# A change to a kernel

A Trainium2 kernel in Tile for eight cores. Each change is traced through the code before it is run; then its result is given, and at the end why.

## The inputs

From the reference program:

~~~python
kernel_name = 'mk_decoder_preln_d1_seqx_r4_9e4102'
~~~

The reference program's inputs, by name, type and shape, before any split over the cores:

~~~text
x: bfloat16 [4, 512, 512]
ctx_2048: bfloat16 [4, 512, 512]
L0_attn_W_qkv: bfloat16 [8192, 512]
L0_attn_W_z: bfloat16 [4096, 512]
L0_attn_W_b: bfloat16 [32, 512]
L0_attn_W_a: bfloat16 [32, 512]
L0_attn_conv_w: bfloat16 [8192, 1, 4]
L0_attn_dt_bias: bfloat16 [32]
L0_attn_A_log: bfloat16 [32]
L0_attn_norm_w: bfloat16 [128]
L0_attn_W_out: bfloat16 [512, 4096]
L0_ffn_w1: bfloat16 [2048, 512]
L0_ffn_w2: bfloat16 [512, 2048]
~~~

## The kernel

This version passes the check below. Parts that the changes do not touch are left out, as marked.

~~~python
import concourse.bass as bass
from concourse import mybir
F32 = mybir.dt.float32
BF = mybir.dt.bfloat16
F16 = mybir.dt.float16
I32 = mybir.dt.int32
ET = mybir.EngineType
AF = mybir.ActivationFunctionType
ALU = mybir.AluOpType
AX = mybir.AxisListType
PSUM = bass.MemoryType.PSUM
DRAM = bass.MemoryType.DRAM
GRP = [list(range(8))]
def input_shard_spec():
    bt = ("core_a", "core_b")
    al = ("core_a", "core_b", "hbm")
    return {
        "x": (bt, None, None),
        "ctx_2048": (bt, None, None),
        "L0_attn_W_z": ("hbm", None),
        "L0_attn_W_b": ("hbm", None),
        "L0_attn_W_a": ("hbm", None),
# ... lines 23 to 28 left out
DBG = None
def dump(nc, name, ap):
    if DBG is not None and name in DBG:
        nc.sync.dma_start(out=DBG[name][:], in_=ap)
def bc(ap, axis, n):
    u = ap.unsqueeze(axis)
    sh = list(u.shape)
    sh[axis] = n
    return u.broadcast_to(sh)
def kernel(tc, ins, outs):
# ... lines 39 to 44 left out
    V, A, P, G, S = nc.vector, nc.scalar, nc.tensor, nc.gpsimd, nc.sync
    from contextlib import ExitStack
    with ExitStack() as st:
        cst = st.enter_context(tc.tile_pool(name="cst", bufs=1))
        fx = st.enter_context(tc.tile_pool(name="fx", bufs=1))
        ov = st.enter_context(tc.tile_pool(name="ov", bufs=1))
        ps_pool = st.enter_context(tc.tile_pool(name="ps", bufs=8, space=PSUM))
        dr = st.enter_context(tc.tile_pool(name="dr", bufs=1, space=DRAM))
        def ps(shape, dt=F32):
            return ps_pool.tile(shape, dt, tag="ps", name="ps")
# ... lines 55 to 61 left out
        xt = ov.tile([128, 4, 512], BF, name="xt", offset=0)
        for i in range(4):
            S.dma_start(out=xt[:, i, :], in_=x[0, i * 128:(i + 1) * 128, :])
        wabT = ov.tile([128, 4, 32], BF, name="wabT", offset=7168)
        S.dma_start_transpose(out=wabT[:, :, 0:16], in_=ins["L0_attn_W_a"][:, :])
        S.dma_start_transpose(out=wabT[:, :, 16:32], in_=ins["L0_attn_W_b"][:, :])
        def wpiece(src):
            t = ov.tile([128, 4, 512], BF, name="wst", tag="wst", bufs=4, offset=7680)
            S.dma_start_transpose(out=t[:], in_=src)
            return t
# ... lines 72 to 76 left out
        def need(i):
            if i < 12 and i not in pieces:
                pieces[i] = wpiece(wsrc[i])
        vecs = cst.tile([1, 32], BF, name="vecs")
        S.dma_start(out=vecs[:, 0:16], in_=ins["L0_attn_dt_bias"][:].unsqueeze(0))
        S.dma_start(out=vecs[:, 16:32], in_=ins["L0_attn_A_log"][:].unsqueeze(0))
        cwn = ov.tile([32, 512], BF, name="cwn", offset=6144)
        cwf = cw[:, :, :].rearrange("(r c) o k -> r (c o k)", c=128)
        S.dma_start(out=cwn[0:8, :], in_=cwf[bass.ds(shalf * 8, 8), :])
        S.dma_start(out=cwn[8:16, :], in_=cwf[bass.ds(shalf * 8 + 16, 8), :])
        S.dma_start(out=cwn[16:32, :], in_=cwf[bass.ds(shalf * 16 + 32, 16), :])
        need(0)
        nwc = cst.tile([128, 1], BF, name="nwc")
        S.dma_start(out=nwc[:], in_=ins["L0_attn_norm_w"][:].unsqueeze(1))
        need(1)
        w1, w2 = ins["L0_ffn_w1"], ins["L0_ffn_w2"]
        w1n = ov.tile([128, 2, 512], BF, name="w1n", offset=83712)
        S.dma_start(out=w1n[:], in_=w1[:, :].rearrange("(a p) f -> p a f", p=128))
        w2n = ov.tile([64, 2048], BF, name="w2n", offset=85760)
        S.dma_start(out=w2n[:], in_=w2[:, :])
        need(2)
        need(3)
        WoT = fx.tile([128, 16, 512], BF, name="WoT")
        S.dma_start_transpose(out=WoT[:], in_=Wo[:, :])
        ident = cst.tile([128, 128], BF, name="ident")
        G.memset(ident[:], 0.0)
        G.affine_select(out=ident[:], in_=ident[:], compare_op=ALU.not_equal, fill=1.0, base=0,
                        pattern=[[-1, 128]], channel_multiplier=1)
        nhalf = cst.tile([128, 4], F32, name="nhalf")
        G.memset(nhalf[:], -0.5)
        istk = cst.tile([128, 64], BF, name="istk")
# ... lines 108 to 111 left out
        istk2 = cst.tile([128, 64], BF, name="istk2")
        G.tensor_scalar(istk2[:], istk[:], 2.0, None, op0=ALU.mult)
        u128 = cst.tile([128, 128], F32, name="u128")
# ... lines 115 to 117 left out
        onesf = cst.tile([128, 128], F32, name="onesf")
        G.memset(onesf[:], 1.0)
        strict = cst.tile([128, 128], BF, name="strict")
# ... lines 121 to 123 left out
        low = cst.tile([128, 128], BF, name="low")
# ... lines 125 to 127 left out
        sel = cst.tile([80, 16], BF, name="sel")
# ... lines 129 to 132 left out
        ones = cst.tile([128, 128], BF, name="ones")
        G.memset(ones[:], 1.0)
        small = st.enter_context(tc.tile_pool(name="small", bufs=4))
        def ln_stats(src_list, n):
            mv = small.tile([128, 4, 2], F32, name="mv")
            for i, s_ in enumerate(src_list):
                bs = small.tile([128, V.BN_STATS_DIM], F32, name="bs")
                V.bn_stats(bs[:], s_)
                V.bn_aggr(mv[:, i, :], bs[:])
            ve = small.tile([128, 4], F32, name="ve")
            V.tensor_scalar(ve[:, 0:n], mv[:, 0:n, 1], 1e-5, None, op0=ALU.add)
            rs = small.tile([128, 4], F32, name="rs")
            G.tensor_tensor(rs[:, 0:n], ve[:, 0:n], nhalf[:, 0:n], op=ALU.pow)
            return mv, rs
        def rsqrt_steps(dst, src, np_, n, pool, its):
            xh = pool.tile([128, n], F32, name="rqx", bufs=1)
            t = pool.tile([128, n], F32, name="rqt", bufs=1)
            V.tensor_scalar(dst.bitcast(I32), src.bitcast(I32), -0.5, 1597463007.0, op0=ALU.mult, op1=ALU.add)
            V.tensor_scalar(xh[0:np_, :], src, -0.5, None, op0=ALU.mult)
            for _ in range(its):
                V.tensor_tensor(t[0:np_, :], dst, dst, op=ALU.mult)
                V.tensor_tensor(t[0:np_, :], t[0:np_, :], xh[0:np_, :], op=ALU.mult)
                yield
                V.scalar_tensor_tensor(dst, t[0:np_, :], 1.5, dst, op0=ALU.add, op1=ALU.mult)
            yield
        hT = ov.tile([128, 4, 512], BF, name="hT", offset=24064)
        mv, rs = ln_stats([xt[:, i, :] for i in range(4)], 4)
        for i in range(4):
            xn = ov.tile([128, 512], BF, name="xn", tag="xn", bufs=2, offset=4096)
            V.tensor_scalar(xn[:], xt[:, i, :], mv[:, i, 0:1], rs[:, i:i + 1], op0=ALU.subtract, op1=ALU.mult)
            pt = ps([128, 4, 128], BF)
            for k in range(4):
                P.transpose(pt[:, k, :], xn[:, k * 128:(k + 1) * 128], ident[:])
            A.activation(hT[:, :, i * 128:(i + 1) * 128], pt[:], AF.Copy)
        pcw = ps([128, 4, 32], BF)
        for k in range(4):
            P.transpose(pcw[:, k, :], cwn[:, k::4], ident[0:32, 0:32])
        wcol = cst.tile([128, 4, 32], BF, name="wcol")
        V.tensor_copy(wcol[:], pcw[:])
        g = cst.tile([128, 64], F32, name="g")
        lnb = cst.tile([128, 64], F32, name="lnb")
        Gc = cst.tile([128, 2, 64], F32, name="Gc")
        ghl = cst.tile([80, 512], BF, name="ghl")
        G.memset(ghl[:], 0.0)
        eg = cst.tile([128, 64], F32, name="eg")
        egc = cst.tile([128, 64], F32, name="egc")
        gsl = cst.tile([128, 64], F32, name="gsl")
        ksl = cst.tile([128, 64], F32, name="ksl")
        kse = cst.tile([128, 64], F32, name="kse")
        Db = fx.tile([128, 4, 16, 128], BF, name="Db")
        dtm = ov.tile([128, 2, 4, 4, 128], F32, name="dtm", offset=98304)
        def gates():
# ... lines 185 to 191 left out
            vbc = cst.tile([128, 32], F32, name="vbc")
            V.tensor_copy(vbc[:, 0:16], pvec[:, 0:16])
            A.activation(vbc[:, 16:32], pvec[:, 16:32], AF.Exp)
            gx = ov.tile([128, 4, 32], F32, name="gx", offset=93952)
            V.tensor_tensor(gx[:, :, 0:16], pab[:, :, 0:16], bc(vbc[:, 0:16], 1, 4), op=ALU.add)
            V.tensor_scalar(gx[:, :, 16:32], pab[:, :, 16:32], -1.0, None, op0=ALU.mult)
            ga = ov.tile([128, 4, 32], F32, name="ga", offset=94464)
# ... lines 199 to 202 left out
            spl = ov.tile([128, 4, 32], F32, name="spl", offset=94976)
            V.scalar_tensor_tensor(spl[:], gx[:], 0.0, ga[:], op0=ALU.max, op1=ALU.add)
            V.scalar_tensor_tensor(g[:].rearrange("p (a h) -> p a h", a=4), spl[:, :, 0:16], -1.0,
                                   bc(vbc[:, 16:32], 1, 4), op0=ALU.mult, op1=ALU.mult)
# ... lines 207 to 216 left out
            gt32 = ov.tile([16, 512], F32, name="gt32", offset=78592)
            V.tensor_copy(gt32[:], pGT[:])
            V.tensor_copy(ghl[0:16, :], gt32[:])
            gr1 = ov.tile([16, 512], F32, name="gr1", offset=80640)
            V.tensor_tensor(gr1[:], gt32[:], ghl[0:16, :], op=ALU.subtract)
            gm16 = ov.tile([16, 512], BF, name="gm16", offset=82688)
# ... lines 223 to 230 left out
        def decay(tt):
            for q in range(4):
                pd = ps([128, 4, 128])
                P.matmul(pd[:], lhsT=ident[:], rhs=bc(low[:], 1, 4), start=True, stop=False)
                for hi in range(4):
                    h = q * 4 + hi
                    P.matmul(pd[:, hi, :], lhsT=sel[:, h:h + 1].broadcast_to([80, 128]),
                             rhs=ghl[:, tt * 128:tt * 128 + 128], start=False, stop=(hi == 3))
                c0 = tt * 16 + q * 4
                V.tensor_tensor(dtm[:, tt % 2, q, :, :], pd[:], bc(gsl[:, c0:c0 + 4], 2, 128), op=ALU.subtract)
                yield
        def decay_exps(pr_):
            for t_ in (2 * pr_, 2 * pr_ + 1):
                for hf in range(2):
                    A.activation(Db[:, t_, hf * 8:hf * 8 + 8, :].rearrange("p (a h) t -> p a h t", a=2),
                                 dtm[:, t_ % 2, 2 * hf:2 * hf + 2, :, :], AF.Exp)
        def gate_exps():
            A.activation(eg[:], Gc[:, 0, :], AF.Exp)
            A.activation(egc[:], Gc[:, 1, :], AF.Exp)
            A.activation(kse[:], ksl[:], AF.Exp)
        pay = ov.tile([128, 2048], BF, name="pay", offset=38912)
        pdr = dr.tile([128, 2048], BF, name="pdr")
        wdr = dr.tile([8, 128, 2048], BF, name="wdr")
        def quant(src, np_, n, sc, aoff, toff):
            sm = small.tile([128, 1], F32, name="qsm")
            V.tensor_reduce(sm[0:np_, :], src, axis=AX.X, op=ALU.add, apply_absolute_value=True)
            V.tensor_scalar(sc, sm[0:np_, :], 1.0 / n, 1e-5, op0=ALU.mult, op1=ALU.max)
            th = small.tile([128, 2], F32, name="qth")
            V.tensor_scalar(th[0:np_, 0:1], sc, 0.5, None, op0=ALU.mult)
            V.tensor_scalar(th[0:np_, 1:2], sc, -0.5, None, op0=ALU.mult)
            a = ov.tile([128, n], BF, name="qa%d" % aoff, offset=aoff)
            V.tensor_scalar(a[0:np_, :], src, th[0:np_, 1:2], None, op0=ALU.is_lt)
            t = ov.tile([128, n], BF, name="qt%d" % toff, offset=toff)
# ... lines 264 to 266 left out
        def wquant():
            for a_ in range(2):
                sc = small.tile([128, 1], F32, name="wsc")
                t = quant(w1n[:, a_, :], 128, 512, sc[:], 89856 + a_ * 2048, 90880 + a_ * 2048)
                yield
                yield
                pt = ps([128, 4, 128], BF)
                for k in range(4):
                    P.transpose(pt[:, k, :], t[:, k * 128:(k + 1) * 128], ident[:])
                A.activation(pay[:, 0:1024].rearrange("p (k c) -> p k c", k=4)[:, :, a_ * 128:(a_ + 1) * 128], pt[:], AF.Copy)
                yield
            sc2 = small.tile([128, 1], F32, name="wsc2")
# ... lines 279 to 282 left out
            for kg in range(4):
                pt = ps([128, 4, 64], BF)
                for kk in range(4):
                    k = kg * 4 + kk
                    P.transpose(pt[:, kk, :], t2[0:64, k * 128:(k + 1) * 128], ident[0:64, 0:64])
                A.activation(pay[:, 1024 + kg * 256:1024 + (kg + 1) * 256].rearrange("p (k c) -> p k c", k=4), pt[:], AF.Copy)
                yield
            S.dma_start(out=pdr[:], in_=pay[:])
            V.tensor_scalar(WoT[:].rearrange("p a b -> p (a b)"), WoT[:].rearrange("p a b -> p (a b)"), nwc[:], None,
                            op0=ALU.mult)
        kq = fx.tile([128, 8, 4, 256], BF, name="kq")
        vtok = fx.tile([128, 4, 16, 128], BF, name="vtok")
        def kk(j, tt):
            return kq[:, j, tt, 0:128]
        def qq(j, tt):
            return kq[:, j, tt, 128:256]
        kqp = [None, None]
        def pre_units(i, c, ct, res, dve_dg):
            w = pieces[i]
            pp = ps([128, 512])
            for k in range(4):
                P.matmul(pp[:], lhsT=w[:, k, c * 128:(c + 1) * 128], rhs=hT[:, k, :], start=(k == 0), stop=(k == 3))
            pre = ov.tile([128, 516], BF, name="pre", tag="pre", bufs=4, offset=28160)
            G.memset(pre[:, 0:4], 0.0)
            A.activation(pre[:, 4:516], pp[:], AF.Copy)
            dg = ov.tile([128, 4, 128], BF, name="dg", tag="dg", bufs=4, offset=34816)
            (V if dve_dg else G).tensor_tensor(dg[:], bc(ident[:], 1, 4), bc(wcol[:, :, ct], 2, 128), op=ALU.mult)
            res.append((pre, dg))
            yield
        def conv_qk(pre, dg, j, isk, sqs):
            pc = ps([128, 512])
            for k in range(4):
                P.matmul(pc[:], lhsT=dg[:, k, :], rhs=pre[:, k + 1:k + 513], start=(k == 0), stop=(k == 3))
            dst = kq[:, j, :, 0:128] if isk else kq[:, j, :, 128:256]
            A.activation(dst, pc[:].rearrange("p (a b) -> p a b", a=4), AF.Silu)
            sq = ov.tile([128, 4, 128], BF, name="sq", tag="sq", bufs=2, offset=32768)
            G.tensor_tensor(sq[:], dst, dst, op=ALU.mult)
            sqs.append((sq, j, isk))
            yield
        def norm_qk(sq, j, isk):
            sqf = sq[:].rearrange("p a b -> p (a b)")
            for tt in range(4):
                P.matmul(kqp[0 if isk else 1][:, tt, j:j + 1], lhsT=sqf[:, tt * 128:(tt + 1) * 128], rhs=ones[:, 0:1],
                         start=True, stop=True)
        def qk_stream(isk):
            res, sqs = [], []
            for n in range(8):
                i = (0 if isk else 2) + n // 4
                need(i)
                yield from pre_units(i, n % 4, n + (8 if isk else 0), res, isk)
                if n % 4 == 3:
                    need(i + 4)
# ... lines 335 to 343 left out
        def v_stream():
            res = []
            def conv(h):
                pre, dg = res[h]
                pc = ps([128, 4, 128])
                for tt in range(4):
                    for k in range(4):
                        s0 = tt * 128 + k + 1
                        P.matmul(pc[:, tt, :], lhsT=pre[:, s0:s0 + 128], rhs=dg[:, k, :],
                                 start=(k == 0), stop=(k == 3))
                A.activation(vtok[:, :, h, :], pc[:], AF.Silu)
                yield
            for h in range(16):
# ... lines 357 to 365 left out
        def z_stream():
            szh[0] = ov.tile([128, 16, 512], BF, name="sz", offset=98304)
            for h in range(16):
                i = 8 + h // 4
                need(i)
                w = pieces[i]
                c = h % 4
                pp = ps([128, 512])
                for k in range(4):
                    P.matmul(pp[:], lhsT=w[:, k, c * 128:(c + 1) * 128], rhs=hT[:, k, :], start=(k == 0), stop=(k == 3))
                A.activation(szh[0][:, h, :], pp[:], AF.Silu)
                yield
        n2 = cst.tile([128, 32], F32, name="n2")
        n1 = cst.tile([128, 32], F32, name="n1")
        ka = cst.tile([128, 32], F32, name="ka")
        ks = cst.tile([128, 64], F32, name="ks")
        skn = cst.tile([128, 64], F32, name="skn")
        q2e = cst.tile([128, 32], F32, name="q2e")
        def knorms():
            k2c = cst.tile([128, 32], F32, name="k2c")
            V.tensor_scalar(k2c[:], kqp[0][:].rearrange("p a b -> p (a b)"), 1e-24, None, op0=ALU.max)
            for _ in rsqrt_steps(n1[:], k2c[:], 128, 32, cst, 3):
                pass
            V.tensor_tensor(n2[:], n1[:], n1[:], op=ALU.mult)
            V.tensor_tensor(ka[:], k2c[:], n1[:], op=ALU.mult)
        def kscales():
            def v3(t):
                return t.rearrange("p (b e) -> p b e", e=2)
            V.scalar_tensor_tensor(v3(skn[:]), v3(eg[:]), -1.0, bc(n1[:], 2, 2), op0=ALU.mult, op1=ALU.mult)
            V.tensor_tensor(v3(ks[:]), v3(kse[:]), bc(n2[:], 2, 2), op=ALU.mult)
        That = [fx.tile([128, 16, 128], BF, name="That%d" % i) for i in range(4)]
        PB = [slice(0, 64), slice(64, 128)]
        def zero_that():
            for t_ in range(4):
                G.memset(That[t_][64:128, :, 0:64], 0.0)
        def kqpart(tt):
            for jg in range(2):
                KQ = ov.tile([128, 4, 128], BF, name="KM", tag="KM", bufs=4, offset=74496)
                pk = ps([128, 4, 128])
                for jj in range(4):
                    j = jg * 4 + jj
                    P.matmul(pk[:, jj, :], lhsT=kk(j, tt), rhs=qq(j, tt), start=True, stop=True)
                c0 = tt * 8 + jg * 4
                V.tensor_tensor(KQ[:], pk[:], bc(n2[:, c0:c0 + 4], 2, 128), op=ALU.mult)
                d_ = Db[:, tt, jg * 8:jg * 8 + 8, :].rearrange("p (j e) t -> p j e t", e=2)
                V.tensor_tensor(d_, bc(KQ[:], 2, 2), d_, op=ALU.mult)
                yield
        def newton(tt, hh):
            h0 = hh * 8
            KM = ov.tile([128, 4, 128], BF, name="KM", tag="KM", bufs=4, offset=74496)
            pk = ps([128, 4, 128])
            for jj in range(4):
                j = hh * 4 + jj
                P.matmul(pk[:, jj, :], lhsT=kk(j, tt), rhs=kk(j, tt), start=True, stop=True)
            for jj in range(4):
                j = hh * 4 + jj
                V.scalar_tensor_tensor(KM[:, jj, :], pk[:, jj, :], n2[:, tt * 8 + j:tt * 8 + j + 1],
                                       strict[:], op0=ALU.mult, op1=ALU.mult)
            Ao = ov.tile([128, 8, 64], BF, name="Ao", tag="Ao", bufs=3, offset=56064)
            U12 = ov.tile([128, 8, 64], BF, name="U12", tag="U12", bufs=6, offset=47872)
            for dst, rows, c0 in ((Ao, PB[0], 0), (Ao, PB[1], 64), (U12, PB[0], 64)):
                V.tensor_tensor(dst[rows, :, :].rearrange("p (j e) t -> p j e t", e=2), bc(KM[rows, :, c0:c0 + 64], 2, 2),
                                Db[rows, tt, h0:h0 + 8, c0:c0 + 64].rearrange("p (j e) t -> p j e t", e=2), op=ALU.mult)
            R = ov.tile([128, 8, 64], BF, name="R", tag="R", bufs=6, offset=59136)
            V.tensor_tensor(R[:], bc(istk[:], 1, 8), Ao[:], op=ALU.subtract)
            yield
            pt = ps([128, 8, 64])
            for hi in range(8):
                for a in PB:
                    P.matmul(pt[a, hi, :], lhsT=Ao[a, hi, :], rhs=istk[a, :], start=True, stop=True)
            At = ov.tile([128, 8, 64], BF, name="At", tag="At", bufs=5, offset=65280)
            V.tensor_tensor(At[:], pt[:], bc(istk[:], 1, 8), op=ALU.add)
            yield
            for it in range(5):
# ... lines 440 to 443 left out
                Z = ov.tile([128, 8, 64], BF, name="Z", tag="Z", bufs=4, offset=70400)
# ... lines 445 to 450 left out
                if it == 4:
# ... lines 452 to 454 left out
                    RT = ov.tile([128, 8, 64], BF, name="RT", tag="RT", bufs=2, offset=54016)
                    A.activation(RT[0:64, :, :], pT[0:64, :, :], AF.Copy)
                R = ov.tile([128, 8, 64], BF, name="R", tag="R", bufs=6, offset=59136)
                A.activation(R[:], pr[:], AF.Copy)
                yield
            ka_ = bc(ka[:, tt * 8 + hh * 4:tt * 8 + hh * 4 + 4], 2, 2)
            for rows, c0 in ((PB[0], 0), (PB[1], 64)):
                G.tensor_tensor(That[tt][rows, h0:h0 + 8, c0:c0 + 64].rearrange("p (j e) t -> p j e t", e=2),
# ... lines 463 to 478 left out
        def prep(tt):
            Ks = ov.tile([128, 16, 128], BF, name="Ks", tag="Ks", bufs=2, offset=78592)
            Kst[tt] = Ks
            for jg in range(2):
                pk = ps([128, 4, 128])
                for jj in range(4):
                    P.matmul(pk[:, jj, :], lhsT=kk(jg * 4 + jj, tt), rhs=ident[:], start=True, stop=True)
                c0 = tt * 16 + jg * 8
                V.tensor_tensor(Ks[:, jg * 8:jg * 8 + 8, :].rearrange("p (j e) c -> p j e c", e=2),
                                bc(pk[:], 2, 2),
                                bc(ks[:, c0:c0 + 8].rearrange("p (j e) -> p j e", e=2), 3, 128), op=ALU.mult)
                yield
        def step(gen):
            try:
                next(gen)
                return True
            except StopIteration:
                return False
        def seq(*gs):
            for g_ in gs:
                yield from g_
        with tc.manual_schedule(engines={ET.PE, ET.Activation, ET.DVE, ET.Pool}):
            kqp[0] = ps([128, 4, 8])
            ga_, kk_ = seq(gates(), decay(0), decay(1)), qk_stream(True)
            step(ga_)
            step(kk_)
            step(kk_)
            zero_that()
            while True:
                a_ = step(ga_)
                b_ = step(kk_)
                b_ = step(kk_) or b_
                if not (a_ or b_):
                    break
            gate_exps()
# ... lines 514 to 517 left out
            def fill_c():
                yield from qk_stream(False)
                V.tensor_scalar(q2e[:], kqp[1][:].rearrange("p a b -> p (a b)"), 1e-24, 1e-6, op0=ALU.max, op1=ALU.mult)
                yield from v_stream()
                yield from z_stream()
            def side():
# ... lines 524 to 527 left out
                for t_ in (0, 1, 2):
                    while newt_done[t_] < 2:
                        yield
                    yield from kqpart(t_)
                    if t_ < 2:
                        yield from prep(t_)
                while newt_done[3] < 2:
                    yield
                yield from kqpart(3)
# ... lines 537 to 545 left out
            rnd, nxt = 0, 0
            while nxt < 8 or chains:
                if nxt < 8 and rnd >= 2.7 * nxt:
                    chains.append((nxt // 2, newton(nxt // 2, nxt % 2)))
                    nxt += 1
                for ch in list(chains):
                    if not step(ch[1]):
                        chains.remove(ch)
                        newt_done[ch[0]] += 1
# ... lines 555 to 559 left out
                rnd += 1
            while True:
                a_ = step(fill)
                b_ = step(wq)
                c_ = step(sd)
                if not (a_ or b_ or c_):
                    break
        sz = szh[0]
        dump(nc, "Db", Db[:])
        with tc.collective(replica_groups=GRP, shared_outs=[wdr[:]], sems=1) as cc:
            inc = cc.remote_dma_broadcast_einops(wdr[:], pdr[:], remote_sem=cc.sems[0], repeat="R p f -> S R p f")
            cc.wait_inc(cc.sems[0], inc, acquire=[wdr[:]], expected_ns=16000)
        wE = ov.tile([128, 8, 2048], BF, name="wE", offset=0)
        St = [ov.tile([128, 4, 128], BF, name="St%d" % i, offset=38912 + i * 1024) for i in range(4)]
        Sd = [ov.tile([128, 4, 128], BF, name="Sd%d" % i, offset=43008 + i * 1024) for i in range(4)]
        xnA = fx.tile([128, 512], BF, name="xnA")
        xnB = fx.tile([128, 512], BF, name="xnB")
        xns = [xnA, xnB]
        x2s = [ov.tile([128, 512], F32, name="x2_0", offset=73472), ov.tile([128, 512], F32, name="x2_1", offset=36864)]
        evd = [dr.tile([8, 64, 512], BF, name="evd%d" % i) for i in range(2)]
        x1s, cxs, vTs = [None] * 2, [None] * 4, [None] * 4
        def e_units(c, q, Es):
            E = ov.tile([128, 4, 128], BF, name="E", tag="E", bufs=6, offset=90880)
            Eq = None
            if c > 0:
# ... lines 585 to 590 left out
                Eq = ov.tile([128, 4, 128], BF, name="Eq", tag="Eq", bufs=4, offset=86784)
# ... lines 592 to 595 left out
                for hi in range(4):
                    A.activation(Eq[:, hi, :], pk[:, hi, :], AF.Copy, scale=eg[:, c0 + hi:c0 + hi + 1])
            Es.append((E, Eq))
        def d_units(c, q, Es):
            E = Es[q][0]
            pq = ps([128, 4, 128])
            for hi in range(4):
                h = q * 4 + hi
                P.matmul(pq[:, hi, :], lhsT=That[c][:, h, :], rhs=vtok[:, c, h, :], start=True, stop=(c == 0))
                if c > 0:
                    P.matmul(pq[:, hi, :], lhsT=That[c][:, h, :], rhs=E[:, hi, :], start=False, stop=True)
            A.activation(E[:], pq[:], AF.Copy)
        def u_units(c, q, Es):
# ... lines 609 to 613 left out
            if c > 0:
                V.tensor_tensor(St[q][:], Sd[q][:], pS[:], op=ALU.add)
            else:
                V.tensor_copy(St[q][:], pS[:])
            if c < 2:
                col = (c + 1) * 16 + q * 4
                G.tensor_tensor(Sd[q][:], St[q][:], bc(egc[:, col:col + 4], 2, 128), op=ALU.mult)
        def o_units(c, q, Es):
            po = ps([128, 4, 128])
            for hi in range(4):
                h = q * 4 + hi
                P.matmul(po[:, hi, :], lhsT=Es[q][0][:, hi, :], rhs=Db[:, c, h, :], start=True, stop=(c == 0))
                if c > 0:
                    P.matmul(po[:, hi, :], lhsT=Es[q][1][:, hi, :], rhs=ident[:], start=False, stop=True)
            d = sz[:, q * 4:q * 4 + 4, c * 128:c * 128 + 128]
            V.tensor_tensor(d, po[:], d, op=ALU.mult)
        def finish_tt(tt):
            i, p_ = tt // 2, tt % 2
            own = slice(64 * p_, 64 * p_ + 64)
            oth = slice(64 - 64 * p_, 128 - 64 * p_)
            if p_ == 0:
                x1s[i] = ov.tile([128, 512], F32, name="x1", tag="x1", bufs=2, offset=69376)
            x1 = x1s[i]
            xo = ov.tile([128, 512], BF, name="xo", offset=94016 if tt == 3 else 77568)
            S.dma_start(out=xo[own, :], in_=x[0, bass.ds(shalf * 64 + 128 * tt, 64), :])
            us = vtok[:, tt, :, :]
            for q in range(4):
                A.activation(us[:, q * 4:q * 4 + 4, :], sz[:, q * 4:q * 4 + 4, tt * 128:tt * 128 + 128], AF.Square)
                if q % 2:
                    yield
            prs = ps([128, 16])
            for h in range(16):
                P.matmul(prs[:, h:h + 1], lhsT=us[:, h, :], rhs=ones[:, 0:1], start=True, stop=True)
            rr = small.tile([128, 16], F32, name="rr", bufs=1)
            V.scalar_tensor_tensor(rr[:].rearrange("p (j e) -> p j e", e=2), prs[:].rearrange("p (j e) -> p j e", e=2),
                                   1.0 / 128, bc(q2e[:, tt * 8:tt * 8 + 8], 2, 2), op0=ALU.mult, op1=ALU.add)
            rp = small.tile([128, 16], F32, name="rp", bufs=1)
            yield from rsqrt_steps(rp[:], rr[:], 128, 16, small, 2)
            rt = small.tile([128, 16], BF, name="rt", bufs=1)
            V.tensor_copy(rt[:], rp[:])
            yield
            prt = ps([16, 128], BF)
            P.transpose(prt[:], rt[:], ident[:])
            rb = small.tile([16, 128], BF, name="rb", bufs=1)
            A.activation(rb[:], prt[:], AF.Copy)
            yield
            for q in range(4):
                pb = ps([128, 4, 128])
                for hi in range(4):
                    h = q * 4 + hi
                    P.matmul(pb[:, hi, :], lhsT=ident[0:16, h:h + 1].broadcast_to([16, 128]), rhs=rb[:],
                             start=True, stop=True)
                for jc in range(2):
                    c0 = tt * 128 + jc * 64
                    yv = kq[:, 2 * q:2 * q + 2, tt, :].rearrange("p j (e t) -> p j e t", e=2)
                    V.tensor_tensor(yv[:, :, :, bass.ds(voff[jc ^ p_], 64)],
                                    pb[:, :, jc * 64:jc * 64 + 64].rearrange("p (j e) t -> p j e t", e=2),
                                    sz[:, q * 4:q * 4 + 4, c0:c0 + 64].rearrange("p (j e) t -> p j e t", e=2), op=ALU.mult)
                yield
            pO = ps([128, 512])
            for h in range(16):
                P.matmul(pO[:], lhsT=kq[:, h // 2, tt, (h % 2) * 128:(h % 2) * 128 + 128], rhs=WoT[:, h, :],
                         start=(h == 0), stop=(h == 15))
                if h % 4 == 3 and h < 15:
                    yield
            snd = ov.tile([128, 512], BF, name="snd", offset=75520)
            A.activation(snd[own, :], pO[oth, :], AF.Copy)
            V.tensor_tensor(x1[own, :], pO[own, :], xo[own, :], op=ALU.add)
            yield
            ev = vtok[own, 0:2, :, :].rearrange("p a b c -> p (a b c)").rearrange("p (r f) -> p r f", r=8)
            dst = evd[p_][:] if i == 0 else ev
            with tc.collective(replica_groups=GRP, shared_outs=[dst], sems=1) as cc:
                inc = cc.remote_dma_broadcast_einops(dst, snd[own, :], remote_sem=cc.sems[0], repeat="R p f -> S R p f" if i == 0 else "R p f -> S p R f")
                cc.wait_inc(cc.sems[0], inc, acquire=[dst], expected_ns=5500)
            if i == 0:
                evs = ov.tile([128, 512], BF, name="evs", offset=97024)
                S.dma_start(out=evs[own, :], in_=evd[p_][bass.ds(spart, 1), :, :].rearrange("a p f -> p (a f)"))
                recv[tt] = evs[own, :]
            else:
                recv[tt] = ev[:, bass.ds(vpart, 1), :].rearrange("p a f -> p (a f)")
            yield
        recv = [None] * 4
        tail = []
        gate = []
        half = []
        exps = [False] * 4
        def tail_const():
            G.memset(xnA[64:128, :], 0.0)
            G.memset(xnB[0:64, :], 0.0)
        def ctx_load(tt):
            i, p_ = tt // 2, tt % 2
            own = slice(64 * p_, 64 * p_ + 64)
            row = 64 - 64 * p_
            if i == 0:
                cx = fx.tile([128, 512], BF, name="cx%d" % p_)
                vT = fx.tile([128, 4, 66], BF, name="vT%d" % p_)
            else:
                cx = ov.tile([128, 512], BF, name="cy%d" % p_, offset=90880 + 1024 * p_)
                vT = ov.tile([128, 4, 66], BF, name="vU%d" % p_, offset=92928 + 544 * p_)
                xns.append(ov.tile([128, 512], BF, name="xnC%d" % p_, offset=86784 + 1024 * p_))
                G.memset(xns[tt][row:row + 64, :], 0.0)
            cxs[tt], vTs[tt] = cx, vT
            G.memset(cx[row:row + 64, :], 0.0)
            G.memset(cx[row:row + 1, :], 1.0)
            S.dma_start(out=cx[own, :], in_=ctx[0, bass.ds(shalf * 64 + 128 * tt, 64), :])
            if i == 0:
                yield
                yield
            pt = ps([128, 4, 64], BF)
            for k in range(4):
                P.transpose(pt[:, k, :], cx[own, k * 128:(k + 1) * 128], ident[own, own])
            G.memset(vT[:, :, 64:66], 1.0)
            V.tensor_copy(vT[:, :, 0:64], pt[:])
            yield
        def xattn(tt):
            i, p_ = tt // 2, tt % 2
            own = slice(64 * p_, 64 * p_ + 64)
            row = 64 - 64 * p_
            while recv[tt] is None or tt >= len(xns):
                yield
            xn_ = xns[tt]
            for _ in range(0 if tail else 6):
                yield
            x1 = x1s[i]
            cx, vT = cxs[tt], vTs[tt]
            V.tensor_tensor(x1[own, :], x1[own, :], recv[tt], op=ALU.add)
            bs = small.tile([128, V.BN_STATS_DIM], F32, name="bs")
            mv = small.tile([128, 2], F32, name="xmv")
            V.bn_stats(bs[own, :], x1[own, :])
            V.bn_aggr(mv[own, :], bs[own, :])
            ve = small.tile([128, 1], F32, name="xve")
            V.tensor_scalar(ve[own, :], mv[own, 1:2], 1e-5, None, op0=ALU.add)
            rs = small.tile([128, 1], F32, name="xrs")
            G.tensor_tensor(rs[own, :], ve[own, :], nhalf[own, 0:1], op=ALU.pow)
            yield
            V.tensor_scalar(xn_[own, :], x1[own, :], mv[own, 0:1], rs[own, :], op0=ALU.subtract, op1=ALU.mult)
            yield
            mx = small.tile([128, 4], F32, name="mx")
            for m in range(4):
                pS = ps([128, 512])
                P.matmul(pS[:], lhsT=xn_[own, m * 128:(m + 1) * 128], rhs=cx[own, :], start=True, stop=True)
                V.reduce_max(mx[:, m:m + 1], pS[:], axis=AX.X)
                if m % 2:
                    yield
            mxb = small.tile([128, 4], BF, name="mxb")
            V.tensor_scalar(mxb[:], mx[:], -1.0, None, op0=ALU.mult)
            yield
            pm = ps([128, 512], BF)
            for m in range(4):
                P.transpose(pm[row:row + 1, m * 128:(m + 1) * 128], mxb[:, m:m + 1], ident[:])
            A.activation(xn_[row:row + 1, :], pm[row:row + 1, :], AF.Copy)
            yield
            yield
            eT = ov.tile([128, 4, 512], BF, name="eT", tag="eT", bufs=2, offset=47872)
            for n in range(4):
                pS = ps([128, 512])
                P.matmul(pS[:], lhsT=cx[:, n * 128:(n + 1) * 128], rhs=xn_[:], start=True, stop=True)
                A.activation(eT[:, n, :], pS[:], AF.Exp, scale=0.125)
                if n % 2:
                    yield
            exps[tt] = True
            pr = ps([128, 4, 128])
            for m in range(4):
                for n in range(4):
                    P.matmul(pr[:, m, 0:65], lhsT=eT[:, n, m * 128:(m + 1) * 128], rhs=vT[:, n, 0:65],
                             start=(n == 0), stop=(n == 3))
            rc = small.tile([128, 4], F32, name="rc")
            V.reciprocal(rc[:], pr[:, :, 64])
            rT = ov.tile([128, 4, 64], BF, name="rT", offset=38912 if tt == 2 else 47104)
            V.tensor_tensor(rT[:], pr[:, :, 0:64], bc(rc[:], 2, 64), op=ALU.mult)
            yield
            yield
            px = ps([128, 512])
            for m in range(4):
                P.matmul(px[own, m * 128:(m + 1) * 128], lhsT=rT[:, m, :], rhs=ident[:], start=True, stop=True)
            V.tensor_tensor(x2s[i][own, :], x1[own, :], px[own, :], op=ALU.add)
            yield
        def ffn(i):
            x2 = x2s[i]
            mv, rs = ln_stats([x2[:]], 1)
            yield
            xn3 = ov.tile([128, 512], F32, name="xn3", offset=56064)
            V.tensor_scalar(xn3[:], x2[:], mv[:, 0, 0:1], rs[:, 0:1], op0=ALU.subtract, op1=ALU.mult)
            def aq(mx_):
                sc = small.tile([128, 3], F32, name="aqs")
                V.tensor_scalar(sc[:, 2:3], mx_, 1.0 / 127.0, 1e-5 / 127.0, op0=ALU.mult, op1=ALU.max)
                V.reciprocal(sc[:, 1:2], sc[:, 2:3])
                return sc
            am = small.tile([128, 1], F32, name="am")
            V.tensor_reduce(am[:], xn3[:], axis=AX.X, op=ALU.max, apply_absolute_value=True)
            sc = aq(am[:])
            xq = ov.tile([128, 512], F16, name="xq", offset=58112)
            V.tensor_scalar(xq[:], xn3[:], sc[:, 1:2], 1536.0, op0=ALU.mult, op1=ALU.add)
            xi = ov.tile([128, 512], BF, name="xi", offset=59136)
            V.tensor_scalar(xi[:], xq[:], -1536.0, 127.0, op0=ALU.add, op1=ALU.min)
            while i == 1 and not half:
                yield
            pt = ps([128, 4, 128], BF)
            for k in range(4):
                P.transpose(pt[:, k, :], xi[:, k * 128:(k + 1) * 128], ident[:])
            xiT = ov.tile([128, 4, 128], BF, name="xiT", offset=60160)[:] if i == 0 else kq[:].rearrange("p a b c -> p (a b c)")[:, 4096:4608].rearrange("p (a b) -> p a b", a=4)
            A.activation(xiT, pt[:], AF.Copy)
            yield
            yield
            if i == 0:
                yield from gate[0]()
            gl = ov.tile([128, 2048], BF, name="gl", offset=61184)[:] if i == 0 else kq[:].rearrange("p a b c -> p (a b c)")[:, 0:2048]
            gm = small.tile([128, 4], F32, name="gm")
            for n in range(4):
                ph = ps([128, 512])
                for k in range(4):
                    P.matmul(ph[:], lhsT=xiT[:, k, :], rhs=wE[:, 2 * n:2 * n + 2, k * 256:(k + 1) * 256],
                             start=(k == 0), stop=(k == 3))
                A.activation(gl[:, n * 512:(n + 1) * 512], ph[:],
                             AF.Gelu_apprx_tanh, scale=sc[:, 2:3])
                V.tensor_reduce(gm[:, n:n + 1], gl[:, n * 512:(n + 1) * 512], axis=AX.X, op=ALU.max,
                                apply_absolute_value=True)
                yield
                yield
            gmm = small.tile([128, 1], F32, name="gmm")
            V.reduce_max(gmm[:], gm[:], axis=AX.X)
            s2 = aq(gmm[:])
            giT = ov.tile([128, 16, 128], BF, name="giT", offset=32768)[:] if i == 0 else kq[:].rearrange("p a b c -> p (a b c)")[:, 2048:4096].rearrange("p (a b) -> p a b", a=16)
            for n in range(4):
                gq = ov.tile([128, 512], F16, name="gq", tag="gq", bufs=2, offset=65280)
                V.tensor_scalar(gq[:], gl[:, n * 512:(n + 1) * 512], s2[:, 1:2], 1536.0, op0=ALU.mult, op1=ALU.add)
                gi = ov.tile([128, 512], BF, name="gi", tag="gi", bufs=2, offset=67328)
                V.tensor_scalar(gi[:], gq[:], -1536.0, 127.0, op0=ALU.add, op1=ALU.min)
                yield
                pt = ps([128, 4, 128], BF)
                for k in range(4):
                    P.transpose(pt[:, k, :], gi[:, k * 128:(k + 1) * 128], ident[:])
                A.activation(giT[:, n * 4:n * 4 + 4, :], pt[:], AF.Copy)
            yield
            if i == 0:
                half.append(True)
            pf = ps([128, 512])
            for k in range(16):
                P.matmul(pf[:], lhsT=giT[:, k, :], rhs=wE[:, :, 1024 + k * 64:1024 + (k + 1) * 64],
                         start=(k == 0), stop=(k == 15))
                if k % 4 == 3 and k < 15:
                    yield
            ob = ov.tile([128, 512], BF, name="ob", offset=76544)
            V.scalar_tensor_tensor(ob[:], pf[:], s2[:, 2:3], x2[:], op0=ALU.mult, op1=ALU.add)
            yield
            dst = vtok[:, 2 * i:2 * i + 2, :, :].rearrange("p a b c -> p (a b c)").rearrange("p (r f) -> p r f", r=8)
            with tc.collective(replica_groups=GRP, shared_outs=[dst], sems=1) as cc:
                inc = cc.remote_dma_broadcast_einops(dst, ob[:], remote_sem=cc.sems[0], repeat="R p f -> S p R f")
                cc.wait_inc(cc.sems[0], inc, acquire=[dst], expected_ns=6000)
            for p_ in range(2):
                o = out[:, :, :].rearrange("b (t h p) f -> t b h p f", h=2, p=64)[2 * i + p_]
                for h_ in range(2):
                    S.dma_start(out=o[:, h_, :, :].rearrange("b p f -> p b f"), in_=dst[64 * p_:64 * p_ + 64, h_::2, :])
            yield
        queue = []
        def wait_units(n):
            for _ in range(n):
                yield
        def f(n=2):
            for _ in range(n):
                for g_ in list(queue):
                    if not step(g_):
                        queue.remove(g_)
        def emit_chunk(c):
            Es = []
            e_units(c, 0, Es)
            e_units(c, 1, Es)
            f(1)
            e_units(c, 2, Es)
            d_units(c, 0, Es)
            f(1)
            e_units(c, 3, Es)
            d_units(c, 1, Es)
            u_units(c, 0, Es)
            f(1)
            d_units(c, 2, Es)
            u_units(c, 1, Es)
            o_units(c, 0, Es)
            f(1)
            d_units(c, 3, Es)
            u_units(c, 2, Es)
            o_units(c, 1, Es)
            f(2)
            u_units(c, 3, Es)
            o_units(c, 2, Es)
            f(2)
            o_units(c, 3, Es)
            f(2)
        with tc.manual_schedule(engines={ET.PE, ET.Activation, ET.DVE, ET.Pool}):
            tail_const()
            S.dma_start(out=wE[:], in_=wdr[:].rearrange("s p f -> p s f"))
            for c in range(4):
                if c == 1:
                    queue.append(finish_tt(0))
                    queue.append(seq(ctx_load(0), ctx_load(1), prep(2)))
                if c == 2:
                    queue.append(prep(3))
                    queue.append(finish_tt(1))
                    x0_ = xattn(0)
                    queue.append(x0_)
                if c == 3:
                    fin2 = finish_tt(2)
                    queue.insert(0, fin2)
                    late = xattn(1)
                    queue.append(late)
                emit_chunk(c)
        tail.append(True)
        rest = [g_ for g_ in queue if g_ is not late and g_ is not fin2]
        def until_done(g_):
            while g_ in queue:
                yield
        def until_exp():
            while not exps[3]:
                yield
        gate.append(until_exp)
        fin3 = finish_tt(3)
        queue = [fin3, fin2] + rest + [seq(ctx_load(2), ctx_load(3)), late, seq(wait_units(6), xattn(2)),
                                       seq(xattn(3), ffn(1)), seq(until_done(late), *[until_done(g_) for g_ in rest], ffn(0))]
        while queue:
            for g_ in list(queue):
                for _ in range(3 if g_ is fin3 else 1):
                    if g_ in queue and not step(g_):
                        queue.remove(g_)
~~~

## The check

Each version is built for the chip and then run in the instruction-level simulator with its race detector on. The run must end, and the outputs must be finite and agree with the reference within bounds. A version can fail by a data race, a semaphore race, a deadlock, NaN or inf, wrong values, a read of memory that it has not written, or a refusal by the build. The simulator fills memory that was never written with NaN and refuses most reads of bytes that still belong to an earlier tile. Tile gives a tile its slot at its first write; tiles of one tag take their slots in the order in which the code first writes them, while other ready work may be reordered; a deadlock over slots is found when the kernel is built.

## Change 1, to the kernel above

~~~diff
--- before.py
+++ after.py
@@ -684,7 +684,7 @@
             dst = evd[p_][:] if i == 0 else ev
             with tc.collective(replica_groups=GRP, shared_outs=[dst], sems=1) as cc:
                 inc = cc.remote_dma_broadcast_einops(dst, snd[own, :], remote_sem=cc.sems[0], repeat="R p f -> S R p f" if i == 0 else "R p f -> S p R f")
-                cc.wait_inc(cc.sems[0], inc, acquire=[dst], expected_ns=5500)
+                cc.wait_inc(cc.sems[0], inc, acquire=[dst], expected_ns=8000)
             if i == 0:
                 evs = ov.tile([128, 512], BF, name="evs", offset=97024)
                 S.dma_start(out=evs[own, :], in_=evd[p_][bass.ds(spart, 1), :, :].rearrange("a p f -> p (a f)"))
@@ -696,6 +696,7 @@
         tail = []
         gate = []
         half = []
+        firsts = []
         exps = [False] * 4
         def tail_const():
             G.memset(xnA[64:128, :], 0.0)
@@ -830,41 +831,52 @@
                                 apply_absolute_value=True)
                 yield
                 yield
+            (firsts if i else half).append(True)
             gmm = small.tile([128, 1], F32, name="gmm")
             V.reduce_max(gmm[:], gm[:], axis=AX.X)
             s2 = aq(gmm[:])
             giT = ov.tile([128, 16, 128], BF, name="giT", offset=32768)[:] if i == 0 else kq[:].rearrange("p a b c -> p (a b c)")[:, 2048:4096].rearrange("p (a b) -> p a b", a=16)
+            gis = []
             for n in range(4):
                 gq = ov.tile([128, 512], F16, name="gq", tag="gq", bufs=2, offset=65280)
                 V.tensor_scalar(gq[:], gl[:, n * 512:(n + 1) * 512], s2[:, 1:2], 1536.0, op0=ALU.mult, op1=ALU.add)
-                gi = ov.tile([128, 512], BF, name="gi", tag="gi", bufs=2, offset=67328)
+                gi = ov.tile([128, 512], BF, name="gi", tag="gi", bufs=4, offset=39936)
                 V.tensor_scalar(gi[:], gq[:], -1536.0, 127.0, op0=ALU.add, op1=ALU.min)
-                yield
+                gis.append(gi)
+                if i == 0:
+                    yield
+            while i == 0 and not firsts:
+                yield
+            for n in range(4):
                 pt = ps([128, 4, 128], BF)
                 for k in range(4):
-                    P.transpose(pt[:, k, :], gi[:, k * 128:(k + 1) * 128], ident[:])
+                    P.transpose(pt[:, k, :], gis[n][:, k * 128:(k + 1) * 128], ident[:])
                 A.activation(giT[:, n * 4:n * 4 + 4, :], pt[:], AF.Copy)
-            yield
-            if i == 0:
-                half.append(True)
-            pf = ps([128, 512])
-            for k in range(16):
-                P.matmul(pf[:], lhsT=giT[:, k, :], rhs=wE[:, :, 1024 + k * 64:1024 + (k + 1) * 64],
-                         start=(k == 0), stop=(k == 15))
-                if k % 4 == 3 and k < 15:
+                if i == 0 or n % 2:
                     yield
+            yield
+            nh = 1 + i
+            w = 512 // nh
             ob = ov.tile([128, 512], BF, name="ob", offset=76544)
-            V.scalar_tensor_tensor(ob[:], pf[:], s2[:, 2:3], x2[:], op0=ALU.mult, op1=ALU.add)
-            yield
-            dst = vtok[:, 2 * i:2 * i + 2, :, :].rearrange("p a b c -> p (a b c)").rearrange("p (r f) -> p r f", r=8)
-            with tc.collective(replica_groups=GRP, shared_outs=[dst], sems=1) as cc:
-                inc = cc.remote_dma_broadcast_einops(dst, ob[:], remote_sem=cc.sems[0], repeat="R p f -> S p R f")
-                cc.wait_inc(cc.sems[0], inc, acquire=[dst], expected_ns=6000)
-            for p_ in range(2):
-                o = out[:, :, :].rearrange("b (t h p) f -> t b h p f", h=2, p=64)[2 * i + p_]
-                for h_ in range(2):
-                    S.dma_start(out=o[:, h_, :, :].rearrange("b p f -> p b f"), in_=dst[64 * p_:64 * p_ + 64, h_::2, :])
-            yield
+            for hh in range(nh):
+                cs = slice(hh * w, hh * w + w)
+                pf = ps([128, w])
+                for k in range(16):
+                    P.matmul(pf[:], lhsT=giT[:, k, :], rhs=wE[:, hh * (8 // nh):(hh + 1) * (8 // nh), 1024 + k * 64:1024 + (k + 1) * 64],
+                             start=(k == 0), stop=(k == 15))
+                    if k % 4 == 3 and k < 15 and i == 0:
+                        yield
+                V.scalar_tensor_tensor(ob[:, cs], pf[:], s2[:, 2:3], x2[:, cs], op0=ALU.mult, op1=ALU.add)
+                yield
+                dst = vtok[:, 2 * i + hh:2 * i + hh + 2 // nh, :, :].rearrange("p a b c -> p (a b c)").rearrange("p (r f) -> p r f", r=8)
+                with tc.collective(replica_groups=GRP, shared_outs=[dst], sems=1) as cc:
+                    inc = cc.remote_dma_broadcast_einops(dst, ob[:, cs], remote_sem=cc.sems[0], repeat="R p f -> S p R f")
+                    cc.wait_inc(cc.sems[0], inc, acquire=[dst], expected_ns=6000)
+                for p_ in range(2):
+                    o = out[:, :, :].rearrange("b (t h p) f -> t b h p f", h=2, p=64)[2 * i + p_]
+                    for h_ in range(2):
+                        S.dma_start(out=o[:, h_, :, cs].rearrange("b p f -> p b f"), in_=dst[64 * p_:64 * p_ + 64, h_::2, :])
+                yield
         queue = []
         def wait_units(n):
             for _ in range(n):
@@ -927,8 +939,9 @@
                 yield
         gate.append(until_exp)
         fin3 = finish_tt(3)
-        queue = [fin3, fin2] + rest + [seq(ctx_load(2), ctx_load(3)), late, seq(wait_units(6), xattn(2)),
-                                       seq(xattn(3), ffn(1)), seq(until_done(late), *[until_done(g_) for g_ in rest], ffn(0))]
+        x2g = seq(wait_units(6), xattn(2))
+        queue = [fin3, fin2] + rest + [seq(ctx_load(2), ctx_load(3)), late, x2g,
+                                       seq(xattn(3), until_done(x2g), ffn(1)), seq(until_done(late), *[until_done(g_) for g_ in rest], ffn(0))]
         while queue:
             for g_ in list(queue):
                 for _ in range(3 if g_ is fin3 else 1):
~~~

### Trace

Step 1. Hunks in diff order.
- `finish_tt`: `expected_ns` goes from 5500 to 8000; semaphore, increment and `acquire` stay the same.
- `firsts = []` is a new Python list beside `half`.
- `ffn`, after the `gl` loop: `(firsts if i else half).append(True)`. The old `half.append` stood after all the `gi` transposes.
- `ffn`, quantisation: `gi` goes from `bufs=2, offset=67328` to `bufs=4, offset=39936`. All four tiles are written first and kept in `gis`. `ffn(0)` yields after each and then waits for `firsts`; `ffn(1)` does not yield.
- `ffn`, transposes: a second loop over `gis[n]` with `ps` tiles.
- `ffn`, output: `nh = 1 + i` column halves, with `pf` of [128, w], `ob[:, cs]`, a `dst` slice of `vtok`, a collective and output DMAs for each half.
- Queue: `x2g` is named, and `until_done(x2g)` precedes `ffn(1)`.

Step 2. `expected_ns=8000`. The wait keeps its semaphore and `inc`, and the same `acquire=[dst]`. The number is an expected duration and alters no count. It may move scheduling only. Closed.

Step 3. Can the Python generators loop forever? `ffn(1)` waits on `half`, which `ffn(0)` appends after its `gl` loop. `ffn(0)` waits on `firsts` only after that append. `ffn(0)` itself first needs `late`, `rest` and `exps[3]`. The last is set in `xattn(3)`, which is ahead of `until_done(x2g)` in its sequence and so does not depend on it. `x2g` is the same object that sits in `queue`, and it is removed at exhaustion. No Python cycle exists.

Step 4. Space at 39936. Four tiles of 512 × 2 = 1024 bytes cover 39936 to 44032. `St[i]` starts at 38912 + 1024i, so `St[1..3]` and the first of `Sd` (43008 to 44032) are overlapped. Their last accesses are in `u_units` and `e_units` of the chunk loop (partly left out), which precedes the tail. `rT` for tt == 2 is 38912 to 39424; `x2_1` ends at 38912; `giT` of `ffn(0)` is 32768 to 36864; the other `rT` starts at 47104. None meets the new range. The placement closes.

Step 5. Order of `gi` writes between the two instances. Both instances use tag `gi` with four slots. Call T the round where `ffn(0)` appends `half`.
- T: `ffn(0)` writes its gi[0], then yields.
- T+1, T+2, T+3: gi[1], gi[2], gi[3].
- T+4: it enters `while i == 0 and not firsts: yield`.
`ffn(1)` stands earlier in the queue, so it can see `half` at T+1 at the earliest. There it emits the `xi` transposes, the `xiT` copy and a yield. T+2 is the second yield. The `gl` pieces come at T+3, T+5, T+7 and T+9. `firsts.append` therefore comes at T+11 or later. By then all four slots hold `ffn(0)`'s tiles, and no transpose of them has been traced.

Step 6. What does `ffn(1)` trace in that round? Without a yield it emits four `gq`/`gi` pairs, then `pt = ps(...)` with transposes of its own gis[0] and a copy, then the same for gis[1]; `if i == 0 or n % 2: yield` stops it at n = 1. Only afterwards, in the same round, `ffn(0)` sees `firsts` and traces `pt = ps(...)` with transposes of its own gis[0].

Step 7. Can the scheduler resolve this by reordering? The tail loop is outside `tc.manual_schedule`, so ready work may be reordered. The needed edges are:
- The first write of `ffn(1)`'s gi[0] needs a slot, which becomes free only when the transposes reading `ffn(0)`'s gi[0] are done.
- Those transposes first-write a `ps` tile. All PSUM tiles share `tag="ps"`, and tiles of one tag are first written in code order. `ffn(1)`'s `pt` for n = 0 stands ahead of it.
- `ffn(1)`'s `pt` for n = 0 is first written by a transpose of `ffn(1)`'s gi[0].
That returns to the start: gi slot → `ffn(0)` transpose → `ps` order → `ffn(1)` transpose → gi slot. Free PSUM banks do not help, because the order of first writes is the blocking edge, not the eight-bank count.

Step 8. Does the old code show why no such cycle existed? `half` was appended after all four `ffn(0)` transposes, and `ffn(1)` could not reach its `gi` before that. Every reader of an `ffn(0)` `gi` was thus traced before `ffn(1)`'s first `gi` write. The new early `half` plus the `firsts` wait removes that. The `gq` tiles, with two slots, have their readers immediately behind them and add no edge of their own.

Step 9. Is there any trip where `ffn(0)` gets out earlier? The only exit from its wait is `firsts`, which is appended by `ffn(1)` immediately before its `gi` block, with no yield between. The order is thus fixed by the Python and is the same on all cores.

Step 10. Remaining output hunk. For i = 1, `vtok[:, 2 + hh:3 + hh]` has 16 × 128 = 2048 elements, so r = 8 and f = 256, matching `ob[:, cs]`. `wE[:, 4*hh:4*hh+4, ...]` gives 4 × 64 = 256 columns, matching `pf` of 1 KiB, inside one bank. The Trainium skill's PSUM page lets a matmul output take up to 512 fp32 columns in a bank, and each half has its own PSUM tile, so the `start` of one group does not clear the other. `x2[:, cs]` was written whole by `xattn`; `until_done(x2g)` makes the partition-half from `xattn(2)` traced before `ffn(1)` reads it. For i = 0 the shapes are unchanged. The output DMA writes `o[:, h_, :, cs]` from [64, 4, 256], which are disjoint columns. These close.

Step 11. Weighing. The space, shapes and Python waits hold. The slot cycle of step 7 follows from the fixed trace order and needs no timing coincidence. It would be met while the build allocates slots, before any run. The forecast is a deadlock over the `gi` slots and the `ps` order.

Verdict before the run: it deadlocks (chance of passing: 6 in 100).

### Result

The version deadlocked.

~~~text
concourse.bass_interp.DeadlockException: Deadlock detected!
Tile gi_5064 (needed by I-5065, InstTensorScalarPtr from kernel.py::844) is waiting for a slot of tag 'gi' (without tag= or offset=, a tile's tag is its name) of pool 'ov' (bufs=4); all of that tag's slots are held by gi_5008, gi_5018, gi_5022, gi_5034.
Tile gq_5070 (needed by I-5071, InstTensorScalarPtr from kernel.py::842) is waiting for a slot of tag 'gq' (without tag= or offset=, a tile's tag is its name) of pool 'ov' (bufs=2); all of that tag's slots are held by gq_5062, gq_5066.
If the tiles on a line above must be live at the same time, raise bufs= for their tag or give some of them another tag.
If tiles on the same bytes must be live at the same time, give one of them other bytes, for example with offset= or a larger ring window.
Core 0, ins I-5069, InstTensorScalarPtr from kernel.py::844 deadlocked waiting for instruction I-5065, InstTensorScalarPtr from kernel.py::844 to start in instruction I-5069
Core 0, ins I-5073, InstTensorScalarPtr from kernel.py::844 deadlocked waiting for instruction I-5071, InstTensorScalarPtr from kernel.py::842 to complete in instruction I-5073
Core 0, ins I-5073, InstTensorScalarPtr from kernel.py::844 deadlocked waiting for instruction I-5069, InstTensorScalarPtr from kernel.py::844 to start in instruction I-5073
Core 0, ins I-5075, InstTensorScalarPtr from kernel.py::842 deadlocked waiting for instruction I-5071, InstTensorScalarPtr from kernel.py::842 to start in instruction I-5075
Core 0, ins I-5077, InstTensorScalarPtr from kernel.py::844 deadlocked waiting for instruction I-5075, InstTensorScalarPtr from kernel.py::842 to complete in instruction I-5077
Core 0, ins I-5079, InstMatmult from kernel.py::853 deadlocked waiting for instruction I-5065, InstTensorScalarPtr from kernel.py::844 to complete in instruction I-5079
[cut]
~~~

## Trying a fix

Step 7 found this cycle. `gi_5064`, written by I-5065, is `ffn(1)`'s first; `gi_5008`, `gi_5018`, `gi_5022` and `gi_5034` are `ffn(0)`'s. I-5079 is an `ffn(1)` transpose; `gq_5070` is secondary; the message is cut. `ffn(1)` needs its own four slots.

~~~diff
--- before.py
+++ after.py
@@ -841,5 +841,5 @@
                 gq = ov.tile([128, 512], F16, name="gq", tag="gq", bufs=2, offset=65280)
                 V.tensor_scalar(gq[:], gl[:, n * 512:(n + 1) * 512], s2[:, 1:2], 1536.0, op0=ALU.mult, op1=ALU.add)
-                gi = ov.tile([128, 512], BF, name="gi", tag="gi", bufs=4, offset=39936)
+                gi = ov.tile([128, 512], BF, name="gi%d" % i, tag="gi%d" % i, bufs=4, offset=39936 if i == 0 else 78592)
                 V.tensor_scalar(gi[:], gq[:], -1536.0, 127.0, op0=ALU.add, op1=ALU.min)
                 gis.append(gi)
~~~

Separate tags let `ffn(1)` write and transpose its tiles without `ffn(0)`'s readers. Its 4096 bytes, 78592 to 82688, overlap only `Ks` among tiles late in the kernel, and those uses are traced earlier. `gq` then drains. The single `ob` slot holds, since both `ffn(1)` sends are traced before `ffn(0)` writes its `ob`. The remaining risk is the extra collective, which the deadlock hid. Chance of passing: 86 in 100.

The patched version passed the check.

The run confirms that the cycle is gone and that the later slots, the split output and the extra collective pass the check; the patched version was not run on a chip. Separate tags and bytes cure the fault for the check and add no wait between the two `ffn` instances. The price is a second ring of 4096 bytes; the early `half`, the batching and both column halves stay. The statement that the uses of `Ks` are traced earlier rests partly on left-out lines, since the printed code shows its writes in `prep` but not its reads.

## Why change 1 failed

The rule that decides the case comes from the statement of the check: a tile gets its slot at its first write, and tiles of one tag are first written in code order. It binds `gi` and `ps` alike. Before the change, `half` came after the last `ffn(0)` transpose of a `gi` tile, so every holder's reader was traced before `ffn(1)` asked for a slot.

On a chip. The build stops while the instructions are being ordered, so no program exists and nothing reaches a chip.

The trace in hindsight. Steps 5 to 7 decided it, and they hold. The four holders in the message bear out the count of step 5. The `ps` edge of step 7 rests on the stated order rule, because the shown part of the message does not name it; that the run passed once `ffn(1)` had its own `gi` slots, with the `ps` order left as it was, agrees with it. Step 8's remark on `gq` holds for the cause, since its wait follows from the stuck `gi` write. Step 4 relied partly on left-out lines of `e_units` and `u_units`. The space, shape and collective points of steps 2, 4 and 10 could not be tested in full by the deadlocked version; they passed in the patched version, where `ffn(1)`'s `gi` tiles lie elsewhere, and only as a whole.

To carry over. When a change batches the writes of a ring's tiles ahead of their readers and lets two interleaved generators share that tag, trace whether the second generator's first write comes before the first one's readers. Then check whether another shared tag, here `ps`, forces those readers to stay behind.
